# A change to a kernel

A Trainium2 kernel in raw Bass. Each change is traced through the code before it is run; then its result is given, and at the end why.

## The inputs

From the reference program:

~~~python
kernel_name = 'mk_prb_d1_jaxref_r8_b2efb3'
~~~

The reference program's inputs, by name, type and shape:

~~~text
L0_attn_x: float32 [8, 1024, 128]
L0_attn_ln_w: float32 [128]
L0_attn_ln_b: float32 [128]
L0_attn_W_in: float32 [772, 128]
L0_attn_conv_w: float32 [512, 4]
L0_attn_conv_b: float32 [512]
L0_attn_dt_bias: float32 [4]
L0_attn_A_log: float32 [4]
L0_attn_D: float32 [4]
L0_attn_rms_w: float32 [256]
L0_attn_W_out: float32 [128, 256]
L0_ffn_kernel_router_DE: float32 [128, 8]
L0_ffn_kernel_gating_EDF: float32 [8, 128, 256]
L0_ffn_kernel_up_EDF: float32 [8, 128, 256]
L0_ffn_kernel_down_EFD: float32 [8, 256, 128]
~~~

## The kernel

This version passes the check below. Parts that the changes do not touch are left out, as marked.

~~~python
from contextlib import ExitStack
import concourse.bass as bass
from concourse import mybir
F32 = mybir.dt.float32
F32R = mybir.dt.float32r
BF16 = mybir.dt.bfloat16
I32 = mybir.dt.int32
ALU = mybir.AluOpType
ACT = mybir.ActivationFunctionType
AX = mybir.AxisListType.X
P = 128
NB, SEQ, D = 8, 1024, 128
NT = NB * SEQ // P
NH, HD = 4, 64
DI = NH * HD
NS = 128
CONV = DI + 2 * NS
TAPS = 4
PADW = 4
SW = SEQ + PADW
GT = 512
GC = GT // P
NG = NB * SEQ // GT
SC = SEQ // P
NCT = CONV // P
NAT = NCT + DI // P
XT0, BT, CT, ZT0 = 0, 2, 3, 4
ORDER = (BT, CT, XT0, XT0 + 1, ZT0, ZT0 + 1)
HALO = TAPS - 1
E, F = 8, 256
K = 2
ROUTE = E + NH
PS = 2 * P
MP = K * NT * P // PS + E
ROW = D + 4
R = 4
EPS = 1e-5
EXP_FLOOR = -104.0
MASKED = -1.0e30
def program(nc, x, ln_w, ln_b, w_in_t, w_dt, conv_w, conv_b, dt_bias, a_log, d_skip, rms_w, w_out_t,
            router, gate_w, up_w, down_w, out):
    ctx = ExitStack()
    with ctx:
        def sb(name, shape, dt=F32):
            return ctx.enter_context(nc.sbuf_tensor(name, shape, dt))
        def sem(name):
            return ctx.enter_context(nc.semaphore(name))
        bank = [ctx.enter_context(nc.psum_tensor(f"bank{i}", [P, 512], F32)) for i in range(8)]
        slots_d = nc.dram_tensor("slots_d", (MP * PS, ROW), F32, kind="Internal").ap()
        moe_d = nc.dram_tensor("moe_d", (K * NT * P, D), F32, kind="Internal").ap()
        cs_d = nc.dram_tensor("cs_d", (2, NT * NH * P), F32, kind="Internal").ap()
        ncs_d = nc.dram_tensor("ncs_d", (2 * NH, NT, P), F32, kind="Internal").ap()
        x_sb = sb("x_sb", [P, NT, D])
        xw_hi = sb("xw_hi", [P, NB * SW], F32R)
        xw_lo = sb("xw_lo", [P, NB * SW], F32R)
        act = sb("act", [P, 2 * NAT * GT])
        raw = sb("raw", [P, NAT * GT])
# ... lines 58 to 80 left out
        mean, var, r1, q_in, sq2, r12, nm, t_a, t_b, ssq, nmr1 = (tok[:, i, :] for i in range(11))
# ... lines 82 to 91 left out
        xdt = sb("xdt", [P, 2, DI])
# ... lines 93 to 95 left out
        y_sb = sb("y_sb", [P, 2, DI])
        yd_sb = sb("yd_sb", [P, DI])
        yg = sb("yg", [P, 2, DI])
        sq = sb("sq", [P, 2, DI])
        state = sb("state", [P, DI])
        state_k = sb("state_k", [P, DI])
        rows = sb("rows", [P, R, K, ROW])
        slot_st = sb("slot_st", [P, R, K], I32)
        w_raw, wo_raw = act[:, 2048:2816], act[:, 2816:3072].rearrange("p (j d) -> p j d", j=2)
        proj = raw[:, 0:NCT * (HALO + GT)].rearrange("p (i n) -> p i n", i=NCT)
        route_sb = raw[:, 2048:2048 + NT * ROUTE].rearrange("p (t c) -> p t c", c=ROUTE)
        xn2 = [m_sb[:, u, :] for u in range(2)]
        xt_g = [l_sb[:, u, :] for u in range(2)]
# ... lines 109 to 120 left out
        eid_f = raw[:, 1220:1220 + MP]
        tokid = raw[:, 1360:1360 + NT].bitcast(I32)
        rev_i = raw[:, 1424:1432].bitcast(I32)
        ddr0 = raw[:, 1440:1440 + 2 * NH * P // 2]
        ym = [raw[:, r * 2 * D:(r + 1) * 2 * D] for r in range(R)]
        ht = [raw[:, (2 * R + u * 4) * P:(2 * R + u * 4 + 4) * P] for u in range(2)]
        gu_sb = act[:, 0:E * 2 * F]
        dn_sb = act[:, E * 2 * F:E * 2 * F + 2 * E * D]
        ld_w, ld_moe_w, st_zero, st_cs, st_out = (sem(n) for n in ("ld_w", "ld_moe_w", "st_zero", "st_cs", "st_out"))
        scatters = sem("scatters")
        ld_x = [sem(f"ld_x{i}") for i in range(8)]
        ld_dd = [sem(f"ld_dd{i}") for i in range(2)]
        scat = [sem(f"scat{i}") for i in range(R)]
        ld_slot = [sem(f"ld_slot{i}") for i in range(R)]
        st_moe = [sem(f"st_moe{i}") for i in range(R)]
        ld_sum = [sem(f"ld_sum{i}") for i in range(2)]
        st_sum = [sem(f"st_sum{i}") for i in range(2)]
        pool_chain, consts, w_hi_done, wdt_done, lnb_done, dtb_ps, wdve_done = (sem(n) for n in (
            "pool_chain", "consts", "w_hi_done", "wdt_done", "lnb_done", "dtb_ps", "wdve_done"))
        dve_chain, act_chain = sem("dve_chain"), sem("act_chain")
        var_done, sq_r1, q_done, sq_q, norm_done = (sem(n) for n in ("var_done", "sq_r1", "q_done", "sq_q", "norm_done"))
        a_xn, a_tp, a_xt, a_xw, a_hi, a_lo, a_rt, a_rs = (sem(n) for n in (
            "a_xn", "a_tp", "a_xt", "a_xw", "a_hi", "a_lo", "a_rt", "a_rs"))
# ... lines 144 to 148 left out
        proj_ps, proj_done, halo_done, tap0_done, taps_done, silu_done, gate_silu = (sem(n) for n in (
            "proj_ps", "proj_done", "halo_done", "tap0_done", "taps_done", "silu_done", "gate_silu"))
        (dd_done, l_done, front_done, b_done, m_done, xdt_done, xde_done, mid_done, yo_done, y_done, keep_done,
         state_done, yt_done, skip_done, gate_done, sq_done, o_done, o_kept, row_done, xn_done) = (sem(n) for n in (
            "dd_done", "l_done", "front_done", "b_done", "m_done", "xdt_done", "xde_done", "mid_done", "yo_done",
            "y_done", "keep_done", "state_done", "yt_done", "skip_done", "gate_done", "sq_done", "o_done", "o_kept",
            "row_done", "xn_done"))
        (xt_done, xts_done, gu_done, silu_m, h_done, ht_done, hts_done, id_done, out_done, ym_done) = (
            sem(n) for n in ("xt_done", "xts_done", "gu_done", "silu_m", "h_done", "ht_done", "hts_done", "id_done",
                             "out_done", "ym_done"))
        ms_done, rms_sq, rms_done, resid_done, moe_sum, part_done, total_done = (sem(n) for n in (
            "ms_done", "rms_sq", "rms_done", "resid_done", "moe_sum", "part_done", "total_done"))
        def heads_b(t, n):
            return t[:, n, :].unsqueeze(2).broadcast_to([P, NH, HD])
        def by_head(t):
            return t.rearrange("p (h c) -> p h c", h=NH)
        def tile_ix(nn):
            return bass.ds(nn, 1)
        def heads_b2(t, nn):
            return t[:, tile_ix(nn), :].rearrange("p a h -> p (a h)").unsqueeze(2).broadcast_to([P, NH, HD])
        def store_sum(sp, k):
            sp.wait_ge(total_done, k + 1)
            o = (k % 2) * 3072
            sp.dma_start(out[:, 8 * k:8 * k + 8, :].rearrange("p t d -> p (t d)"), act[:, o:o + 1024])\
                .then_inc(st_sum[k % 2], 16)
        block = ctx.enter_context(nc.Block())
        def over_sequences(eng, body):
            body(0)
            with eng.Fori(1, NB - 1) as b:
                body(b)
            body(NB - 1)
        def over_pairs(eng, stages):
            lags = [lag for _, lag in stages]
            lo = 1 + -(-max(lags) // R)
            hi = (MP + min(lags)) // R
            def turn(m, checked):
                for r in range(R):
                    for fn, lag in stages:
                        if not checked or 0 <= m * R + r - lag < MP:
                            fn(m + (r - lag) // R, (r - lag) % R)
            for m in range(lo):
                turn(m, True)
            with eng.Fori(lo, hi) as m:
                turn(m, False)
            for m in range(hi, -(-(MP + max(lags)) // R)):
                turn(m, True)
        def is_first(m):
            return isinstance(m, int) and m <= 0
        def is_last(b):
            return isinstance(b, int) and b == NB - 1
        def group_act(g):
            return act[:, (g % 2) * NAT * GT:(g % 2 + 1) * NAT * GT].rearrange("p (t n) -> p t n", n=GT)
        def in_group(j):
            return slice((j % GC) * P, (j % GC + 1) * P)
        @block.sync
        def _(sp):
            for i in range(8):
                sp.dma_start(x_sb[:, 8 * i:8 * i + 8, :], x[:, 8 * i:8 * i + 8, :]).then_inc(ld_x[i], 16)
            for dst, src in ((cols[:, 0:1], ln_w), (cols[:, 1:2], ln_b), (cols[:, 2:6], conv_b), (cols[:, 6:8], d_skip),
                             (cols[:, 8:10], rms_w), (w_raw, w_in_t), (wdt_sb[:, :], w_dt), (rdt_w[:, 0:E], router),
                             (wo_raw, w_out_t), (dtb_in, dt_bias.broadcast_to([P, NH])),
                             (alog_in, a_log.broadcast_to([P, NH])), (taps[:, :, :], conv_w)):
                sp.dma_start(dst, src).then_inc(ld_w, 16)
            sp.wait_ge(consts, 1)
            for i in range(8):
                n = MP * PS // P // 8
                sp.dma_start(slots_d[i * n * P:(i + 1) * n * P, :].rearrange("(t p) c -> p t c", p=P),
                             rows[:, 0, 0, :].unsqueeze(1).broadcast_to([P, n, ROW])).then_inc(st_zero, 16)
            sp.wait_ge(csp_done, 4)
            for hl in range(2):
                sp.dma_start(cs_d[hl].rearrange("(k p l) -> p k l", p=P, l=P),
                             csp[:, hl, :, :].bitcast(F32)).then_inc(st_cs, 16)
                for k in range(2):
                    nt = NT // 2
                    for h in range(NH):
                        sp.dma_start(ncs_d[hl * NH + h, k * nt:(k + 1) * nt, :],
                                     csp[h:P:NH, 2 + hl, k, :].bitcast(F32)).then_inc(st_cs, 16)
            sp.wait_ge(st_cs, 16 * 2 * (1 + 2 * NH))
            sp.wait_ge(wdve_done, 1)
            def dd_loads(b):
                for i in range(SC // 2):
                    if not (is_first(b) and i < 2):
                        sp.wait_ge(dd_done, b * SC + 2 * i - 2)
                    n = b * SC + 2 * i
                    sp.dma_start(dd_l[0:8, i % 2, :, :].bitcast(F32), ncs_d[:, bass.ds(n, 2), :])\
                        .then_inc(ld_dd[i % 2], 16)
                    sp.dma_start(dd_r[8:10, i % 2, :].bitcast(F32), cs_d[:, bass.ds(n * NH * P, 2 * NH * P)])\
                        .then_inc(ld_dd[i % 2], 16)
            over_sequences(sp, dd_loads)
            sp.wait_ge(gate_done, NT)
            sp.wait_ge(mid_done, NT)
            sp.dma_start(gu_sb.rearrange("p (e g f) -> p e g f", e=E, g=2)[:, :, 0, :],
                         gate_w.rearrange("e d f -> d e f")).then_inc(ld_moe_w, 16)
            sp.dma_start(gu_sb.rearrange("p (e g f) -> p e g f", e=E, g=2)[:, :, 1, :],
                         up_w.rearrange("e d f -> d e f")).then_inc(ld_moe_w, 16)
            sp.dma_start(dn_sb.rearrange("p (j d) -> p j d", d=D),
                         down_w.rearrange("e (j p) d -> p (e j) d", p=P)).then_inc(ld_moe_w, 16)
            for r in range(R):
                sp.wait_ge(scat[r], 16 * K * NT // R)
            def slot_load(m, r):
                if not is_first(m):
                    sp.wait_ge(id_done, (m - 1) * R + r + 1)
                sp.dma_start(rows[:, r, :, :], slots_d[bass.ds((m * R + r) * PS, PS), :]
                             .rearrange("(p c) v -> p c v", c=2)).then_inc(ld_slot[r], 16)
            over_pairs(sp, [(slot_load, 0)])
            for r in range(R):
                sp.wait_ge(st_moe[r], 16 * 2 * MP // R)
            for k in range(8):
                if k >= 2:
                    sp.wait_ge(st_sum[k % 2], 16 * (k // 2))
                    sp.wait_ge(total_done, k - 1)
                o = (k % 2) * 3072
                sp.dma_start(act[:, o:o + 1024], x[:, 8 * k:8 * k + 8, :].rearrange("p t d -> p (t d)"))\
                    .then_inc(ld_sum[k % 2], 16)
                for c in range(K):
                    sp.dma_start(act[:, o + 1024 * (c + 1):o + 1024 * (c + 2)].rearrange("p (t d) -> p t d", d=D),
                                 moe_d[(c * NT + 8 * k) * P:(c * NT + 8 * k + 8) * P, :]
                                 .rearrange("(t p) d -> p t d", p=P)).then_inc(ld_sum[k % 2], 16)
                if k >= 1:
                    store_sum(sp, k - 1)
            store_sum(sp, 7)
            for u in range(2):
                sp.wait_ge(st_sum[u], 16 * 4)
        @block.gpsimd
        def _(pool):
            n = [0]
            def chain(ins):
                n[0] += 1
                ins.then_inc(pool_chain, 1)
                pool.wait_ge(pool_chain, n[0])
# ... lines 279 to 303 left out
            pool.wait_ge(norm_done, 2)
            pool.wait_ge(st_zero, 16 * 8)
            pool.wait_ge(slots_done, 1)
            def inputs_to_end(nn, u):
                pool.wait_ge(xdt_done, nn + 1)
                nc.gpsimd.tensor_tensor(by_head(xde[:, u, :]), by_head(xdt[:, u, :]), heads_b2(e_end, nn),
                                        ALU.mult).then_inc(xde_done, 1)
            def prepare_rows(b, j):
# ... lines 312 to 315 left out
                nc.gpsimd.tensor_copy(rows[:, r, :, D:D + 2],
                                      meta[:, tile_ix(nn), :, :].rearrange("p a k v -> p (a k) v")).then_inc(row_done, 1)
                nc.gpsimd.tensor_copy(slot_st[:, r, :],
                                      slot_i[:, tile_ix(nn), :].rearrange("p a k -> p (a k)")).then_inc(row_done, 1)
                pool.wait_ge(xn_done, nn + 1)
                pool.sem_inc(scatters, 1)
                nc.gpsimd.tensor_copy(rows[:, r, 1, 0:D], rows[:, r, 0, 0:D]).then_inc(row_done, 1)
                pool.wait_ge(row_done, 3 * (nn + 1))
                pool.sem_inc(scatters, 1)
            def scatter(r, c):
                nc.gpsimd.indirect_dma_start(
                    out=slots_d, out_offset=bass.IndirectOffsetOnAxis(ap=slot_st[:, r, c:c + 1], axis=0),
                    in_=rows[:, r, c, :], in_offset=None).then_inc(scat[r], 16)
# ... lines 329 to 342 left out
            def moe_scatter(m, r):
                pool.wait_ge(id_done, m * R + r + 1)
                pool.wait_ge(ym_done, m * R + r + 1)
                pool.sem_inc(scatters, 1)
                for c in range(2):
                    nc.gpsimd.indirect_dma_start(
                        out=moe_d, out_offset=bass.IndirectOffsetOnAxis(ap=slot_st[:, r, c:c + 1], axis=0),
                        in_=ym[r][:, c * D:(c + 1) * D], in_offset=None,
                        bounds_check=K * NT * P - 1, oob_is_err=False).then_inc(st_moe[r], 16)
            over_pairs(pool, [(moe_scatter, 0)])
            for k in range(8):
                o = (k % 2) * 3072
                pool.wait_ge(ld_sum[k % 2], 48 * (k // 2 + 1))
                nc.gpsimd.tensor_tensor(act[:, o + 1024:o + 2048], act[:, o + 1024:o + 2048],
                                        act[:, o + 2048:o + 3072], ALU.add).then_inc(moe_sum, 1)
        @block.scalar
        def _(act_e):
            A = nc.scalar.activation
            n = [0]
            def chain(ins):
                n[0] += 1
                ins.then_inc(act_chain, 1)
                act_e.wait_ge(act_chain, n[0])
# ... lines 366 to 368 left out
            A(sq2, q_in, ACT.Sqrt).then_inc(sq_q, 1)
            act_e.wait_ge(ld_w, 16 * 12)
            A(a_pos, alog_in, ACT.Exp).then_inc(a_exp, 1)
            A(w_hi[:, :], w_raw, ACT.Copy).then_inc(w_hi_done, 1)
            for i in range(2):
                A(wo_sb[:, i, :], wo_raw[:, i, :], ACT.Copy, scale=rms_c[:, i:i + 1]).then_inc(w_hi_done, 1)
            def group(it):
                for u in range(2):
                    g = it * 2 + u
                    act_e.wait_ge(a_tp, g + 1)
                    if not is_first(it):
                        act_e.wait_ge(a_rt, g - 1)
                        act_e.wait_ge(a_lo, g - 1)
                    A(xt_g[u], bank[u][:, :], ACT.Copy).then_inc(a_xt, 1)
                    A(xwf[u], bank[u][:, :], ACT.Identity, bias=lnb_c, scale=lnw_c).then_inc(a_xw, 1)
                    act_e.wait_ge(sq_q, 1)
                    act_e.wait_ge(a_xw, g + 1)
                    A(xw_hi[:, bass.ds(it * SW + PADW + u * GT, GT)], xwf[u], ACT.Copy).then_inc(a_hi, 1)
            group(0)
            with act_e.Fori(1, NB) as it:
                group(it)
            act_e.wait_ge(dabs, 1)
            A(th[2], th[1], ACT.Exp, scale=-1.0).then_inc(dexp, 1)
            act_e.wait_ge(cs_copied, 2)
            A(e_cs[:, :, :], cs_sb[:, :, :], ACT.Exp).then_inc(e_done, 1)
# ... lines 394 to 402 left out
            act_e.wait_ge(norm_done, 2)
            act_e.wait_ge(st_zero, 16 * 8)
            act_e.wait_ge(slots_done, 1)
            act_e.wait_ge(eid_done, 1)
            def keep_proj(g6, i, par):
                act_e.wait_ge(proj_ps, g6 + i + 1)
                t = ORDER[i]
                A(proj[:, t, HALO:] if t < NCT else group_act(par)[:, t, :], bank[0][:, :], ACT.Copy)\
                    .then_inc(proj_done, 1)
            def tap0(g6, i, par):
                act_e.wait_ge(proj_done, g6 + i + 1)
                t = ORDER[i]
                A(group_act(par)[:, t, :], proj[:, t, HALO:], ACT.Identity, bias=cb_c[:, t:t + 1],
                  scale=taps[:, t, HALO:]).then_inc(tap0_done, 1)
            def halo(g, par):
                src = proj[:, :, GT:] if par else xw_hi[:, 0:HALO].bitcast(F32).unsqueeze(1).broadcast_to([P, NCT, HALO])
                A(proj[:, :, 0:HALO], src, ACT.Copy).then_inc(halo_done, 1)
                act_e.wait_ge(halo_done, g + 1)
            def silu(g, par):
                act_e.wait_ge(taps_done, (g + 1) * NCT * HALO)
                act_e.wait_ge(proj_done, (g + 1) * NAT)
                conv, gate = (act[:, (par * NAT + t) * GT:(par * NAT + t + n) * GT]
                              for t, n in ((0, NCT), (NCT, NAT - NCT)))
                A(conv, conv, ACT.Silu).then_inc(silu_done, 1)
                A(gate, gate, ACT.Silu).then_inc(gate_silu, 1)
            def decays(nn, u):
                act_e.wait_ge(dd_done, nn + 1)
                A(l_sb[:, u, :], bank[2][:, :], ACT.Exp).then_inc(l_done, 1)
# ... lines 431 to 437 left out
            def row(nn, r, uses):
                act_e.wait_ge(norm_done, 2)
                if uses is not None:
                    act_e.wait_ge(scat[r], 16 * K * uses)
                t = tile_ix(nn)
                A(rows[:, r, 0, 0:D], x_sb[:, t, :].rearrange("p a d -> p (a d)"), ACT.Identity,
                  bias=nmr1[:, t], scale=r1[:, t]).then_inc(xn_done, 1)
            def keep_out(nn):
                act_e.wait_ge(norm_done, 2)
                act_e.wait_ge(o_done, nn + 1)
                act_e.wait_ge(xn_done, nn + 1)
                A(x_sb[:, tile_ix(nn), :].rearrange("p a d -> p (a d)"), bank[7][:, 0:D], ACT.Copy)
                A(ssq[:, tile_ix(nn)], bank[7][:, D:D + 1], ACT.Copy).then_inc(o_kept, 1)
            def square(nn, u):
                act_e.wait_ge(gate_done, nn + 1)
                A(sq[:, u, :], yg[:, u, :], ACT.Square).then_inc(sq_done, 1)
            def sequence(b):
# ... lines 455 to 474 left out
                        tap0(g6, 2, 1 - g)
                    row(nn, j % R, None if first and j < R else b * 2 + j // R)
                    if more and q < 3:
                        keep_proj(g6, 2 * q + 1, 1 - g)
                    if more and q < 2:
                        tap0(g6, 2 * q + 1, 1 - g)
            over_sequences(act_e, sequence)
            keep_out(NT - 4)
            keep_out(NT - 3)
            for n_ in (NT - 2, NT - 1):
                square(n_, n_ % 2)
            for n_ in (NT - 2, NT - 1):
                keep_out(n_)
            act_e.wait_ge(ms_done, 1)
            A(t_b, t_a, ACT.Sqrt).then_inc(rms_sq, 1)
            def silu_pair(m, r):
                act_e.wait_ge(gu_done, m * R + r + 1)
                for c in range(2):
                    a = A(l_sb[:, r % 2, c * F:(c + 1) * F], bank[2 + 2 * (r % 2) + c][:, 0:F], ACT.Silu)
                a.then_inc(silu_m, 1)
            def hidden_keep(m, r):
                act_e.wait_ge(ht_done, m * R + r + 1)
                A(ht[r % 2], bank[6 + r % 2][:, :], ACT.Copy).then_inc(hts_done, 1)
            over_pairs(act_e, [(silu_pair, 1), (hidden_keep, 2)])
            act_e.wait_ge(rms_done, 1)
            for k in range(8):
                act_e.wait_ge(ld_sum[k % 2], 48 * (k // 2 + 1))
                for i in range(8):
                    t, o = 8 * k + i, (k % 2) * 3072 + i * D
                    A(act[:, o:o + D], act[:, o:o + D], ACT.Identity, bias=nmr1[:, t:t + 1],
                      scale=r12[:, t:t + 1]).then_inc(resid_done, 1)
        @block.tensor
        def _(pe):
            mm = nc.tensor.matmul
            pe.wait_ge(lnb_done, 1)
            mm(bank[7][:, 0:NH], lnb_b[:, :], wdt_sb[:, :], start=True, stop=True).then_inc(dtb_ps, 1)
            pe.wait_ge(wdt_done, 1)
            pe.wait_ge(consts, 2)
# ... lines 513 to 534 left out
            mm(bank[7][:, 0:256], upper[:, :], adt, start=True, stop=True)
            mm(bank[7][:, 256:512], ones[:, :], adt, start=True, stop=True).then_inc(cs_ps, 1)
            pe.wait_ge(cs_copied, 2)
            csf = cs_sb[:, :, :].rearrange("p t h -> p (t h)")
# ... lines 539 to 542 left out
            mm(bank[4][:, :], strict_b[:, :], ohf, start=True, stop=True)
            mm(bank[5][:, :], ones_b[:, :], ohf, start=True, stop=True).then_inc(rank_ps, 1)
            pe.wait_ge(wdve_done, 1)
            pe.wait_ge(w_hi_done, 3)
            for done in (a_hi, a_xt, a_xw, a_rs):
                pe.wait_ge(done, NG)
            pe.wait_ge(a_lo, NG)
            def project(b, half, g6, i):
                if not (isinstance(g6, int) and g6 + i < 1):
# ... lines 552 to 558 left out
            def exponents(b, j):
                nn, pr, o = b * SC + j, (j // 2) % 2, j % 2
                pe.wait_ge(ld_dd[pr], 32 * (b * 2 + j // 4 + 1))
                if not (is_first(b) and j < 1):
                    pe.wait_ge(l_done, nn)
                mm(bank[2][:, :], dd_l[:, pr, o, :], dd_r[:, pr, o * NH * P:(o + 1) * NH * P], start=True, stop=False)
                mm(bank[2][:, :], ident_b[:, :], mask_b[:, :].unsqueeze(1).broadcast_to([P, NH, P]),
                   start=False, stop=True).then_inc(dd_done, 1)
            def front(b, j):
                if j % GC == 0:
                    pe.wait_ge(silu_done, b * 2 + j // GC + 1)
                ab, cs, fb = group_act(j // GC), in_group(j), bank[3 + j % 2]
                mm(fb[:, 0:P], ab[:, BT, cs], ab[:, CT, cs], start=True, stop=True)
                for i, t in enumerate((XT0, XT0 + 1, BT)):
                    tp = nc.tensor.transpose(fb[:, (i + 1) * P:(i + 2) * P], ab[:, t, cs], ident[:, :])
                tp.then_inc(front_done, 1)
            def middle(b, j):
# ... lines 576 to 584 left out
                if j:
                    mm(bank[5][:, DI:2 * DI], group_act(j // GC)[:, CT, in_group(j)], state[:, :], start=True, stop=True)
                mm(bank[6][:, 0:DI], b_sb[:, u, :], xde[:, u, :], start=True, stop=True).then_inc(mid_done, 1)
            def turn_y(nn, u, early):
                pe.wait_ge(y_done, nn + 1)
                if not early:
                    pe.wait_ge(skip_done, nn)
                for c in range(2):
                    tp = nc.tensor.transpose(bank[1][:, c * P:(c + 1) * P], y_sb[:, u, c * P:(c + 1) * P], ident[:, :])
                tp.then_inc(yt_done, 1)
            def project_out(nn, u, early):
                pe.wait_ge(sq_done, nn + 1)
                if not early:
                    pe.wait_ge(o_kept, nn)
                for c in range(2):
                    mm(bank[7][:, 0:D], yg[:, u, c * P:(c + 1) * P], wo_sb[:, c, :], start=(c == 0), stop=(c == 1))
                for c in range(2):
                    m = mm(bank[7][:, D:D + 1], sq[:, u, c * P:(c + 1) * P], ones[:, 0:1], start=(c == 0),
                           stop=(c == 1))
                m.then_inc(o_done, 1)
# ... lines 605 to 632 left out
            over_sequences(pe, sequence)
            project_out(NT - 3, (NT - 3) % 2, False)
            turn_y(NT - 1, (NT - 1) % 2, False)
            project_out(NT - 2, (NT - 2) % 2, False)
            project_out(NT - 1, (NT - 1) % 2, False)
            pe.wait_ge(o_kept, NT)
            pe.wait_ge(ld_moe_w, 48)
            def expert(m, r):
                return pe.value_load(eid[0:1, bass.ds(m * R + r, 1)], min_val=0, max_val=E - 1)
            def gate_up(m, r):
                ex = expert(m, r)
                pe.wait_ge(xts_done, m * R + r + 1)
                for c in range(2):
                    gu = mm(bank[2 + 2 * (r % 2) + c][:, :], xdt[:, r % 2, c * P:(c + 1) * P],
                            gu_sb[:, bass.ds(ex * (2 * F), 2 * F)], start=True, stop=True)
                gu.then_inc(gu_done, 1)
            def turn_x(m, r):
                pe.wait_ge(ld_slot[r], 16 * (m + 1))
                for c in range(2):
                    tp = nc.tensor.transpose(bank[0][:, c * P:(c + 1) * P], rows[:, r, c, 0:D], ident[:, :])
                tp.then_inc(xt_done, 1)
            def turn_h(m, r):
                pe.wait_ge(h_done, m * R + r + 1)
                for i in range(4):
                    tp = nc.tensor.transpose(bank[6 + r % 2][:, i * P:(i + 1) * P], m_sb[:, r % 2, i * P:(i + 1) * P],
                                             ident[:, :])
                tp.then_inc(ht_done, 1)
            def down(m, r):
                ex = expert(m, r)
                pe.wait_ge(hts_done, m * R + r + 1)
                if not (is_first(m) and r < 1):
                    pe.wait_ge(ym_done, m * R + r)
                for c in range(2):
                    for f in range(2):
                        o = mm(bank[1][:, c * D:(c + 1) * D], ht[r % 2][:, (2 * c + f) * P:(2 * c + f + 1) * P],
                               dn_sb[:, bass.ds(ex * (2 * D) + f * D, D)], start=(f == 0), stop=(f == 1))
                o.then_inc(out_done, 1)
            over_pairs(pe, [(gate_up, 1), (turn_x, 0), (turn_h, 2), (down, 3)])
        @block.vector
        def _(dve):
            V = nc.vector
            n = [0]
            def chain(ins):
                n[0] += 1
                ins.then_inc(dve_chain, 1)
                dve.wait_ge(dve_chain, n[0])
# ... lines 679 to 693 left out
            chain(V.tensor_scalar(var, var, 1.0 / D, None, ALU.mult))
            V.tensor_scalar(t_a, var, EPS, None, ALU.add).then_inc(var_done, 1)
            dve.wait_ge(sq_r1, 1)
            chain(V.reciprocal(r1, t_b))
# ... lines 698 to 701 left out
            chain(V.reciprocal(r12, sq2))
            V.tensor_tensor(nmr1, nm, r1, ALU.mult).then_inc(norm_done, 1)
            V.tensor_tensor(r12, r12, r1, ALU.mult).then_inc(norm_done, 1)
            dve.wait_ge(norm_done, 2)
            dve.wait_ge(ld_w, 16 * 12)
            chain(V.memset(lnb_b[:, :], 1.0))
            V.tensor_scalar(lnb_b[:, :], lnb_b[:, :], lnb_c, None, ALU.mult).then_inc(lnb_done, 1)
# ... lines 709 to 716 left out
            for i in range(2):
                for a in range(2):
                    last = V.tensor_copy(dd_r[0:8, i, a * NH * P:(a + 1) * NH * P], ddr0[0:8, :])
            last.then_inc(wdve_done, 1)
            V.tensor_copy(rev, rev_i)
            V.tensor_copy(iota_f, iota_r)
# ... lines 723 to 750 left out
            def over_tok(c):
                return c.unsqueeze(1).broadcast_to([P, NT, NH])
# ... lines 753 to 785 left out
            def over_e(c):
                return c.unsqueeze(2).broadcast_to([P, NT, E])
            def over_t(c):
                return c.unsqueeze(1).broadcast_to([P, NT, E])
# ... lines 790 to 848 left out
            def other_taps(g, par, lo, hi):
                for n_ in range(lo, hi):
# ... lines 851 to 856 left out
                    V.scalar_tensor_tensor(out=group_act(par)[:, t, :], in0=proj[:, t, k:k + GT],
                                           scalar=taps[:, t, k:k + 1], in1=group_act(par)[:, t, :],
                                           op0=ALU.mult, op1=ALU.add).then_inc(taps_done, 1)
            def by_token(b, j, fill):
                nn, u = b * SC + j, j % 2
                fb = bank[3 + u]
                dve.wait_ge(front_done, nn + 1)
                V.tensor_tensor(by_head(xdt[:, u, :]), by_head(fb[:, P:P + DI]), heads_b2(dts, nn),
                                ALU.mult).then_inc(xdt_done, 1)
                V.tensor_copy(b_sb[:, u, :], fb[:, 3 * P:4 * P]).then_inc(b_done, 1)
                fill()
                dve.wait_ge(l_done, nn + 1)
                V.tensor_tensor(m_sb[:, u, :].rearrange("p (h l) -> p h l", h=NH),
                                l_sb[:, u, :].rearrange("p (h l) -> p h l", h=NH),
                                fb[:, 0:P].unsqueeze(1).broadcast_to([P, NH, P]), ALU.mult).then_inc(m_done, 1)
            def outputs(b, j):
                nn, u, later = b * SC + j, j % 2, b * (SC - 1) + j
                dve.wait_ge(mid_done, nn + 1)
                if j:
                    if not (is_first(b) and j == 1):
                        dve.wait_ge(y_done, nn)
                    V.tensor_tensor(by_head(yo_sb[:, :]), by_head(bank[5][:, DI:2 * DI]), heads_b2(e_cs, nn),
                                    ALU.mult).then_inc(yo_done, 1)
                    dve.wait_ge(keep_done, later)
                    V.tensor_tensor(state[:, :], state_k[:, :], bank[6][:, 0:DI], ALU.add).then_inc(state_done, 1)
                    dve.wait_ge(yo_done, later)
                    V.tensor_tensor(y_sb[:, u, :], yo_sb[:, :], bank[5][:, 0:DI], ALU.add).then_inc(y_done, 1)
                else:
                    V.tensor_copy(state[:, :], bank[6][:, 0:DI]).then_inc(state_done, 1)
                    V.tensor_copy(y_sb[:, u, :], bank[5][:, 0:DI]).then_inc(y_done, 1)
            def skip(nn, j):
                ab, cs = group_act(j // GC), in_group(j)
                dve.wait_ge(yt_done, nn + 1)
                if not (isinstance(nn, int) and nn < 1):
                    dve.wait_ge(gate_done, nn)
                for c in range(2):
                    sk = V.scalar_tensor_tensor(out=yd_sb[:, c * P:(c + 1) * P], in0=ab[:, XT0 + c, cs],
                                                scalar=ds_c[:, c:c + 1], in1=bank[1][:, c * P:(c + 1) * P],
                                                op0=ALU.mult, op1=ALU.add)
                sk.then_inc(skip_done, 1)
            def gate(nn, j, group):
                ab, cs, u = group_act(j // GC), in_group(j), j % 2
                dve.wait_ge(skip_done, nn + 1)
                if j % GC == 0:
                    dve.wait_ge(gate_silu, group + 1)
                V.tensor_tensor(yg[:, u, :].rearrange("p (c l) -> p c l", c=2),
                                yd_sb[:, :].rearrange("p (c l) -> p c l", c=2), ab[:, ZT0:ZT0 + 2, cs],
                                ALU.mult).then_inc(gate_done, 1)
            FILL = (((0, 0), (0, 0), (0, 1), (1, 3)),
                    ((3, 4), (4, 5), (5, 6), (6, 7)),
# ... lines 907 to 914 left out
                    def fill(place):
                        if not (last and g == 1):
                            other_taps(b * 2 + g + 1, 1 - g, *FILL[q][place])
# ... lines 918 to 924 left out
                    if not (first and j < 2):
                        gate(nn - 2, (j - 2) % SC, b * 2 + (j - 2) // GC)
                    fill(1)
                    if not (last and j == SC - 1):
                        by_token(b, j + 1, lambda: fill(2))
                    fill(3)
            over_sequences(dve, sequence)
            outputs(NB - 1, SC - 1)
            for n_ in (NT - 2, NT - 1):
                skip(n_, n_ % SC)
                gate(n_, n_ % SC, NG - 1)
            dve.wait_ge(o_kept, NT)
            V.tensor_scalar(t_a, ssq, 1.0 / DI, EPS, ALU.mult, ALU.add).then_inc(ms_done, 1)
            dve.wait_ge(rms_sq, 1)
            chain(V.reciprocal(var, t_b))
            V.tensor_scalar(r12, r1, 1.0, None, ALU.add).then_inc(rms_done, 1)
            for r in range(R):
                dve.wait_ge(scat[r], 16 * K * NT // R)
            def x_keep(m, r):
                dve.wait_ge(xt_done, m * R + r + 1)
                V.tensor_copy(xdt[:, r % 2, :], bank[0][:, 0:PS]).then_inc(xts_done, 1)
            def destination(m, r):
                if not is_first(m):
                    dve.wait_ge(st_moe[r], 16 * 2 * m)
                V.tensor_copy(slot_st[:, r, :], rows[:, r, :, D]).then_inc(id_done, 1)
            def hidden(m, r):
                dve.wait_ge(silu_m, m * R + r + 1)
                for c in range(2):
                    h = V.scalar_tensor_tensor(out=m_sb[:, r % 2, c * F:(c + 1) * F],
                                               in0=l_sb[:, r % 2, c * F:(c + 1) * F],
                                               scalar=rows[:, r, c, D + 1:D + 2],
                                               in1=bank[2 + 2 * (r % 2) + c][:, F:2 * F], op0=ALU.mult, op1=ALU.mult)
                h.then_inc(h_done, 1)
            def y_keep(m, r):
                dve.wait_ge(out_done, m * R + r + 1)
                V.tensor_copy(ym[r], bank[1][:, 0:2 * D]).then_inc(ym_done, 1)
            over_pairs(dve, [(y_keep, 4), (x_keep, 0), (hidden, 1), (destination, 1)])
            for k in range(8):
                o = (k % 2) * 3072
                for i in range(8):
                    t = 8 * k + i
                    dve.wait_ge(resid_done, t + 1)
                    V.scalar_tensor_tensor(out=act[:, o + i * D:o + (i + 1) * D], in0=x_sb[:, t, :],
                                           scalar=var[:, t:t + 1], in1=act[:, o + i * D:o + (i + 1) * D],
                                           op0=ALU.mult, op1=ALU.add).then_inc(part_done, 1)
                dve.wait_ge(part_done, 8 * (k + 1))
                dve.wait_ge(moe_sum, k + 1)
                V.tensor_tensor(act[:, o:o + 1024], act[:, o:o + 1024], act[:, o + 1024:o + 2048], ALU.add)\
                    .then_inc(total_done, 1)
def kernel(**inputs):
    import numpy as np
    import concourse.bacc as bacc
    from concourse.bass_utils import run_bass_kernel_spmd
    a = {k.removeprefix("L0_"): np.asarray(v) for k, v in inputs.items()}
    xi = a["attn_x"]
    w_in = a["attn_W_in"]
    arrays = {
        "x": xi.reshape(NT, P, D).transpose(1, 0, 2),
        "ln_w": a["attn_ln_w"].reshape(D, 1),
        "ln_b": a["attn_ln_b"].reshape(D, 1),
        "w_in_t": w_in[:DI + CONV].T,
        "w_dt": w_in[DI + CONV:].T,
        "conv_w": a["attn_conv_w"].reshape(NCT, P, TAPS).transpose(1, 0, 2),
        "conv_b": a["attn_conv_b"].reshape(NCT, P).T,
        "dt_bias": a["attn_dt_bias"].reshape(1, NH),
        "a_log": a["attn_A_log"].reshape(1, NH),
        "d_skip": np.repeat(a["attn_D"], HD).reshape(2, P).T,
        "rms_w": a["attn_rms_w"].reshape(2, P).T,
        "w_out_t": a["attn_W_out"].T.reshape(2, P, D).transpose(1, 0, 2),
        "router": a["ffn_kernel_router_DE"],
        "gate_w": a["ffn_kernel_gating_EDF"],
        "up_w": a["ffn_kernel_up_EDF"],
        "down_w": a["ffn_kernel_down_EFD"],
    }
    nc = bacc.Bacc("TRN2", target_bir_lowering=False, num_devices=1)
    feeds, args = {}, []
    for name, v in arrays.items():
        v = np.ascontiguousarray(v)
        feeds[f"in_{name}"] = v
        args.append(nc.dram_tensor(f"in_{name}", v.shape, mybir.dt.from_np(v.dtype), kind="ExternalInput").ap())
    args.append(nc.dram_tensor("out_0", (P, NT, D), F32, kind="ExternalOutput").ap())
    program(nc, *args)
    r = run_bass_kernel_spmd(nc, [feeds], core_ids=[0])
    got = r.results[0]["out_0"]
    return np.ascontiguousarray(got.transpose(1, 0, 2)).reshape(NB, SEQ, D)
~~~

## The check

Each version is built for the chip and then run in the instruction-level simulator with its race detector on. The run must end, and the outputs must be finite and agree with the reference within bounds. A version can fail by a data race, a semaphore race, a deadlock, NaN or inf, wrong values, a read of memory that it has not written, or a refusal by the build. The simulator fills memory that was never written with NaN and refuses most reads of bytes that still belong to an earlier tile. The race detector takes semaphore waits and drains, with what follows from them, as order. Queue order serves between TensorE's matmuls and transposes, except in the row-tile case below; on another engine it does not order a compute instruction's write after an earlier compute instruction's read, whatever the distance. It also counts as data races, when nothing orders them, two engines on one PSUM bank and 32-partition quadrant, reads included; two matmuls from different row tiles of one tiling mode into one bank and quadrant; and two Pool instructions in which different Q7 cores both read or both write the same 16 partitions, the cores being counted from each operand's start partition. A wait on an engine's compute instruction covers its earlier compute instructions. Most reads of SBUF or PSUM bytes last written under another tensor's name are refused, padding included.

## Change 1, to the kernel above

~~~diff
--- before.py
+++ after.py
@@ -34,6 +34,7 @@
 MP = K * NT * P // PS + E
 ROW = D + 4
 R = 4
+TURN0, TURN1 = 2, MP // R
 EPS = 1e-5
 EXP_FLOOR = -104.0
 MASKED = -1.0e30
@@ -99,6 +100,8 @@
         sq = sb("sq", [P, 2, DI])
         state = sb("state", [P, DI])
         state_k = sb("state_k", [P, DI])
+        x_hi = sb("x_hi", [P, 2, PS], F32R)
+        x_lo = sb("x_lo", [P, 2, PS], F32R)
         rows = sb("rows", [P, R, K, ROW])
         slot_st = sb("slot_st", [P, R, K], I32)
         w_raw, wo_raw = act[:, 2048:2816], act[:, 2816:3072].rearrange("p (j d) -> p j d", j=2)
@@ -124,17 +127,21 @@
         ddr0 = raw[:, 1440:1440 + 2 * NH * P // 2]
         ym = [raw[:, r * 2 * D:(r + 1) * 2 * D] for r in range(R)]
         ht = [raw[:, (2 * R + u * 4) * P:(2 * R + u * 4 + 4) * P] for u in range(2)]
-        gu_sb = act[:, 0:E * 2 * F]
-        dn_sb = act[:, E * 2 * F:E * 2 * F + 2 * E * D]
-        ld_w, ld_moe_w, st_zero, st_cs, st_out = (sem(n) for n in ("ld_w", "ld_moe_w", "st_zero", "st_cs", "st_out"))
+        gu_raw = [raw[:, i * 1024:(i + 1) * 1024] for i in range(3)] + [act[:, 0:1024]]
+        gu_hi, gu_lo = xw_hi[:, 0:E * 2 * F], xw_lo[:, 0:E * 2 * F]
+        dn_sb = act[:, 1024:1024 + 2 * E * D]
+        x_again = [act[:, 3072 + r * D:3072 + (r + 1) * D] for r in range(R)]
+        y_ch = [[t[:, o + c * 1024:o + (c + 1) * 1024].rearrange("p (t d) -> p t d", d=D) for c in range(K)]
+                for t, o in ((act, 0), (act, 2048), (act, 4096), (raw, 0))]
+        ld_w, ld_moe_w, ld_moe_w2, st_zero, st_cs, st_out = (sem(n) for n in ("ld_w", "ld_moe_w", "ld_moe_w2", "st_zero", "st_cs", "st_out"))
         scatters = sem("scatters")
         ld_x = [sem(f"ld_x{i}") for i in range(8)]
         ld_dd = [sem(f"ld_dd{i}") for i in range(2)]
         scat = [sem(f"scat{i}") for i in range(R)]
         ld_slot = [sem(f"ld_slot{i}") for i in range(R)]
         st_moe = [sem(f"st_moe{i}") for i in range(R)]
-        ld_sum = [sem(f"ld_sum{i}") for i in range(2)]
-        st_sum = [sem(f"st_sum{i}") for i in range(2)]
+        ld_again = [sem(f"ld_again{i}") for i in range(R)]
+        ld_sum = [sem(f"ld_sum{i}") for i in range(8)]
         pool_chain, consts, w_hi_done, wdt_done, lnb_done, dtb_ps, wdve_done = (sem(n) for n in (
             "pool_chain", "consts", "w_hi_done", "wdt_done", "lnb_done", "dtb_ps", "wdve_done"))
         dve_chain, act_chain = sem("dve_chain"), sem("act_chain")
@@ -156,8 +163,9 @@
         (xt_done, xts_done, gu_done, silu_m, h_done, ht_done, hts_done, id_done, out_done, ym_done) = (
             sem(n) for n in ("xt_done", "xts_done", "gu_done", "silu_m", "h_done", "ht_done", "hts_done", "id_done",
                              "out_done", "ym_done"))
-        ms_done, rms_sq, rms_done, resid_done, moe_sum, part_done, total_done = (sem(n) for n in (
-            "ms_done", "rms_sq", "rms_done", "resid_done", "moe_sum", "part_done", "total_done"))
+        gu_hi_done, gu_lo_done, xhi_done = sem("gu_hi_done"), sem("gu_lo_done"), sem("xhi_done")
+        ms_done, rms_sq, rms_done, resid_done, x_summed, moe_sum, total_done = (sem(n) for n in (
+            "ms_done", "rms_sq", "rms_done", "resid_done", "x_summed", "moe_sum", "total_done"))
         def heads_b(t, n):
             return t[:, n, :].unsqueeze(2).broadcast_to([P, NH, HD])
         def by_head(t):
@@ -166,31 +174,28 @@
             return bass.ds(nn, 1)
         def heads_b2(t, nn):
             return t[:, tile_ix(nn), :].rearrange("p a h -> p (a h)").unsqueeze(2).broadcast_to([P, NH, HD])
-        def store_sum(sp, k):
-            sp.wait_ge(total_done, k + 1)
-            o = (k % 2) * 3072
-            sp.dma_start(out[:, 8 * k:8 * k + 8, :].rearrange("p t d -> p (t d)"), act[:, o:o + 1024])\
-                .then_inc(st_sum[k % 2], 16)
         block = ctx.enter_context(nc.Block())
         def over_sequences(eng, body):
             body(0)
             with eng.Fori(1, NB - 1) as b:
                 body(b)
             body(NB - 1)
-        def over_pairs(eng, stages):
-            lags = [lag for _, lag in stages]
-            lo = 1 + -(-max(lags) // R)
-            hi = (MP + min(lags)) // R
+        def over_pairs(eng, stages, beside=()):
             def turn(m, checked):
                 for r in range(R):
                     for fn, lag in stages:
                         if not checked or 0 <= m * R + r - lag < MP:
                             fn(m + (r - lag) // R, (r - lag) % R)
-            for m in range(lo):
+                    if not checked:
+                        for fn in beside:
+                            fn(m - TURN0, r)
+            lags = [lag for _, lag in stages]
+            assert (TURN1 - TURN0) * R == NT and 0 <= min(lags) and max(lags) <= R
+            for m in range(TURN0):
                 turn(m, True)
-            with eng.Fori(lo, hi) as m:
+            with eng.Fori(TURN0, TURN1) as m:
                 turn(m, False)
-            for m in range(hi, -(-(MP + max(lags)) // R)):
+            for m in range(TURN1, -(-(MP + max(lags)) // R)):
                 turn(m, True)
         def is_first(m):
             return isinstance(m, int) and m <= 0
@@ -235,14 +240,17 @@
                     sp.dma_start(dd_r[8:10, i % 2, :].bitcast(F32), cs_d[:, bass.ds(n * NH * P, 2 * NH * P)])\
                         .then_inc(ld_dd[i % 2], 16)
             over_sequences(sp, dd_loads)
+            def gate_up_load(dst, e, n, signal):
+                for g, w in enumerate((gate_w, up_w)):
+                    sp.dma_start(dst.rearrange("p (e g f) -> p e g f", e=n, g=2)[:, :, g, :],
+                                 w[e:e + n].rearrange("e d f -> d e f")).then_inc(signal, 16)
+            sp.wait_ge(taps_done, NG * NCT * HALO)
+            gate_up_load(raw[:, 0:3072], 0, 6, ld_moe_w)
+            sp.wait_ge(gate_done, NT - GC)
+            gate_up_load(act[:, 0:1024], 6, 2, ld_moe_w2)
+            sp.dma_start(dn_sb.rearrange("p (j d) -> p j d", d=D),
+                         down_w.rearrange("e (j p) d -> p (e j) d", p=P)).then_inc(ld_moe_w2, 16)
             sp.wait_ge(gate_done, NT)
-            sp.wait_ge(mid_done, NT)
-            sp.dma_start(gu_sb.rearrange("p (e g f) -> p e g f", e=E, g=2)[:, :, 0, :],
-                         gate_w.rearrange("e d f -> d e f")).then_inc(ld_moe_w, 16)
-            sp.dma_start(gu_sb.rearrange("p (e g f) -> p e g f", e=E, g=2)[:, :, 1, :],
-                         up_w.rearrange("e d f -> d e f")).then_inc(ld_moe_w, 16)
-            sp.dma_start(dn_sb.rearrange("p (j d) -> p j d", d=D),
-                         down_w.rearrange("e (j p) d -> p (e j) d", p=P)).then_inc(ld_moe_w, 16)
             for r in range(R):
                 sp.wait_ge(scat[r], 16 * K * NT // R)
             def slot_load(m, r):
@@ -250,25 +258,26 @@
                     sp.wait_ge(id_done, (m - 1) * R + r + 1)
                 sp.dma_start(rows[:, r, :, :], slots_d[bass.ds((m * R + r) * PS, PS), :]
                              .rearrange("(p c) v -> p c v", c=2)).then_inc(ld_slot[r], 16)
-            over_pairs(sp, [(slot_load, 0)])
+            def load_next(m, r):
+                sp.wait_ge(x_summed, m * R + r + 1)
+                sp.dma_start(x_again[r], x[:, bass.ds((m * R + r + R) % NT, 1), :].rearrange("p a d -> p (a d)"))\
+                    .then_inc(ld_again[r], 16)
+            for r in range(R):
+                sp.dma_start(x_again[r], x[:, r, :]).then_inc(ld_again[r], 16)
+            over_pairs(sp, [(slot_load, 0)], [load_next])
             for r in range(R):
                 sp.wait_ge(st_moe[r], 16 * 2 * MP // R)
             for k in range(8):
-                if k >= 2:
-                    sp.wait_ge(st_sum[k % 2], 16 * (k // 2))
-                    sp.wait_ge(total_done, k - 1)
-                o = (k % 2) * 3072
-                sp.dma_start(act[:, o:o + 1024], x[:, 8 * k:8 * k + 8, :].rearrange("p t d -> p (t d)"))\
-                    .then_inc(ld_sum[k % 2], 16)
+                if k >= 4:
+                    sp.wait_ge(total_done, k - 3)
                 for c in range(K):
-                    sp.dma_start(act[:, o + 1024 * (c + 1):o + 1024 * (c + 2)].rearrange("p (t d) -> p t d", d=D),
+                    sp.dma_start(y_ch[k % 4][c],
                                  moe_d[(c * NT + 8 * k) * P:(c * NT + 8 * k + 8) * P, :]
-                                 .rearrange("(t p) d -> p t d", p=P)).then_inc(ld_sum[k % 2], 16)
-                if k >= 1:
-                    store_sum(sp, k - 1)
-            store_sum(sp, 7)
-            for u in range(2):
-                sp.wait_ge(st_sum[u], 16 * 4)
+                                 .rearrange("(t p) d -> p t d", p=P)).then_inc(ld_sum[k], 16)
+            for k in range(8):
+                sp.wait_ge(total_done, k + 1)
+                sp.dma_start(out[:, 8 * k:8 * k + 8, :], x_sb[:, 8 * k:8 * k + 8, :]).then_inc(st_out, 16)
+            sp.wait_ge(st_out, 16 * 8)
         @block.gpsimd
         def _(pool):
             n = [0]
@@ -351,10 +360,8 @@
                         bounds_check=K * NT * P - 1, oob_is_err=False).then_inc(st_moe[r], 16)
             over_pairs(pool, [(moe_scatter, 0)])
             for k in range(8):
-                o = (k % 2) * 3072
-                pool.wait_ge(ld_sum[k % 2], 48 * (k // 2 + 1))
-                nc.gpsimd.tensor_tensor(act[:, o + 1024:o + 2048], act[:, o + 1024:o + 2048],
-                                        act[:, o + 2048:o + 3072], ALU.add).then_inc(moe_sum, 1)
+                pool.wait_ge(ld_sum[k], 32)
+                nc.gpsimd.tensor_tensor(y_ch[k % 4][0], y_ch[k % 4][0], y_ch[k % 4][1], ALU.add).then_inc(moe_sum, 1)
         @block.scalar
         def _(act_e):
             A = nc.scalar.activation
@@ -478,7 +485,16 @@
                         keep_proj(g6, 2 * q + 1, 1 - g)
                     if more and q < 2:
                         tap0(g6, 2 * q + 1, 1 - g)
+                    if last and g == 1 and q:
+                        weights_high(q - 1)
+            def weights_high(i):
+                if i < 3:
+                    act_e.wait_ge(ld_moe_w, 32)
+                else:
+                    act_e.wait_ge(ld_moe_w2, 48)
+                A(gu_hi[:, i * 1024:(i + 1) * 1024], gu_raw[i], ACT.Copy).then_inc(gu_hi_done, 1)
             over_sequences(act_e, sequence)
+            weights_high(3)
             keep_out(NT - 4)
             keep_out(NT - 3)
             for n_ in (NT - 2, NT - 1):
@@ -495,14 +511,15 @@
             def hidden_keep(m, r):
                 act_e.wait_ge(ht_done, m * R + r + 1)
                 A(ht[r % 2], bank[6 + r % 2][:, :], ACT.Copy).then_inc(hts_done, 1)
-            over_pairs(act_e, [(silu_pair, 1), (hidden_keep, 2)])
-            act_e.wait_ge(rms_done, 1)
-            for k in range(8):
-                act_e.wait_ge(ld_sum[k % 2], 48 * (k // 2 + 1))
-                for i in range(8):
-                    t, o = 8 * k + i, (k % 2) * 3072 + i * D
-                    A(act[:, o:o + D], act[:, o:o + D], ACT.Identity, bias=nmr1[:, t:t + 1],
-                      scale=r12[:, t:t + 1]).then_inc(resid_done, 1)
+            def y_keep(m, r):
+                act_e.wait_ge(out_done, m * R + r + 1)
+                A(ym[r], bank[1][:, 0:2 * D], ACT.Copy).then_inc(ym_done, 1)
+            def residual(m, r):
+                act_e.wait_ge(rms_done, 1)
+                act_e.wait_ge(ld_again[r], 16 * (m + 1))
+                t = tile_ix(m * R + r)
+                A(x_again[r], x_again[r], ACT.Identity, bias=nmr1[:, t], scale=r12[:, t]).then_inc(resid_done, 1)
+            over_pairs(act_e, [(y_keep, 4), (silu_pair, 1), (hidden_keep, 2)], [residual])
         @block.tensor
         def _(pe):
             mm = nc.tensor.matmul
@@ -636,15 +653,16 @@
             project_out(NT - 2, (NT - 2) % 2, False)
             project_out(NT - 1, (NT - 1) % 2, False)
             pe.wait_ge(o_kept, NT)
-            pe.wait_ge(ld_moe_w, 48)
+            pe.wait_ge(gu_lo_done, 1)
             def expert(m, r):
                 return pe.value_load(eid[0:1, bass.ds(m * R + r, 1)], min_val=0, max_val=E - 1)
             def gate_up(m, r):
                 ex = expert(m, r)
                 pe.wait_ge(xts_done, m * R + r + 1)
                 for c in range(2):
-                    gu = mm(bank[2 + 2 * (r % 2) + c][:, :], xdt[:, r % 2, c * P:(c + 1) * P],
-                            gu_sb[:, bass.ds(ex * (2 * F), 2 * F)], start=True, stop=True)
+                    for a, (xs, w) in enumerate(((x_hi, gu_hi), (x_hi, gu_lo), (x_lo, gu_hi))):
+                        gu = mm(bank[2 + 2 * (r % 2) + c][:, :], xs[:, r % 2, c * P:(c + 1) * P],
+                                w[:, bass.ds(ex * (2 * F), 2 * F)], start=(a == 0), stop=(a == 2))
                 gu.then_inc(gu_done, 1)
             def turn_x(m, r):
                 pe.wait_ge(ld_slot[r], 16 * (m + 1))
@@ -928,11 +946,20 @@
                     if not (last and j == SC - 1):
                         by_token(b, j + 1, lambda: fill(2))
                     fill(3)
+                    if last and g == 1 and q:
+                        weights_low(q - 1)
+            def weights_low(i):
+                dve.wait_ge(gu_hi_done, i + 1)
+                c = slice(i * 1024, (i + 1) * 1024)
+                w = V.tensor_tensor(gu_lo[:, c], gu_raw[i], gu_hi[:, c].bitcast(F32), ALU.subtract)
+                if i == 3:
+                    w.then_inc(gu_lo_done, 1)
             over_sequences(dve, sequence)
             outputs(NB - 1, SC - 1)
             for n_ in (NT - 2, NT - 1):
                 skip(n_, n_ % SC)
                 gate(n_, n_ % SC, NG - 1)
+            weights_low(3)
             dve.wait_ge(o_kept, NT)
             V.tensor_scalar(t_a, ssq, 1.0 / DI, EPS, ALU.mult, ALU.add).then_inc(ms_done, 1)
             dve.wait_ge(rms_sq, 1)
@@ -942,7 +969,10 @@
                 dve.wait_ge(scat[r], 16 * K * NT // R)
             def x_keep(m, r):
                 dve.wait_ge(xt_done, m * R + r + 1)
-                V.tensor_copy(xdt[:, r % 2, :], bank[0][:, 0:PS]).then_inc(xts_done, 1)
+                V.tensor_copy(x_hi[:, r % 2, :], bank[0][:, 0:PS]).then_inc(xhi_done, 1)
+                dve.wait_ge(xhi_done, m * R + r + 1)
+                V.tensor_tensor(x_lo[:, r % 2, :], bank[0][:, 0:PS], x_hi[:, r % 2, :].bitcast(F32), ALU.subtract)\
+                    .then_inc(xts_done, 1)
             def destination(m, r):
                 if not is_first(m):
                     dve.wait_ge(st_moe[r], 16 * 2 * m)
@@ -955,22 +985,18 @@
                                                scalar=rows[:, r, c, D + 1:D + 2],
                                                in1=bank[2 + 2 * (r % 2) + c][:, F:2 * F], op0=ALU.mult, op1=ALU.mult)
                 h.then_inc(h_done, 1)
-            def y_keep(m, r):
-                dve.wait_ge(out_done, m * R + r + 1)
-                V.tensor_copy(ym[r], bank[1][:, 0:2 * D]).then_inc(ym_done, 1)
-            over_pairs(dve, [(y_keep, 4), (x_keep, 0), (hidden, 1), (destination, 1)])
+            def residual(m, r):
+                dve.wait_ge(resid_done, m * R + r + 1)
+                t = tile_ix(m * R + r)
+                xt = x_sb[:, t, :].rearrange("p a d -> p (a d)")
+                V.scalar_tensor_tensor(out=xt, in0=xt, scalar=var[:, t], in1=x_again[r], op0=ALU.mult, op1=ALU.add)\
+                    .then_inc(x_summed, 1)
+            over_pairs(dve, [(x_keep, 0), (hidden, 1), (destination, 1)], [residual])
             for k in range(8):
-                o = (k % 2) * 3072
-                for i in range(8):
-                    t = 8 * k + i
-                    dve.wait_ge(resid_done, t + 1)
-                    V.scalar_tensor_tensor(out=act[:, o + i * D:o + (i + 1) * D], in0=x_sb[:, t, :],
-                                           scalar=var[:, t:t + 1], in1=act[:, o + i * D:o + (i + 1) * D],
-                                           op0=ALU.mult, op1=ALU.add).then_inc(part_done, 1)
-                dve.wait_ge(part_done, 8 * (k + 1))
+                dve.wait_ge(x_summed, NT)
                 dve.wait_ge(moe_sum, k + 1)
-                V.tensor_tensor(act[:, o:o + 1024], act[:, o:o + 1024], act[:, o + 1024:o + 2048], ALU.add)\
-                    .then_inc(total_done, 1)
+                V.tensor_tensor(x_sb[:, 8 * k:8 * k + 8, :], x_sb[:, 8 * k:8 * k + 8, :],
+                                y_ch[k % 4][0], ALU.add).then_inc(total_done, 1)
 def kernel(**inputs):
     import numpy as np
     import concourse.bacc as bacc
~~~

### Trace

1. Diff, in order.
 - Constants: TURN0=2, TURN1=MP//R. MP = 2·64·128/256+8 = 72, so TURN1=18.
 - New x_hi and x_lo, F32R.
 - Aliases: gu_raw in raw and act; gu_hi/gu_lo in xw_hi/xw_lo[0:4096]; dn_sb = act[1024:3072]; x_again[r] = act[3072+128r : +128]; y_ch at act 0, 2048, 4096 and raw 0.
 - Semaphores ld_moe_w2, ld_again[4], ld_sum[8], gu_hi_done, gu_lo_done, xhi_done, x_summed.
 - over_pairs gains `beside`.
 - SP: early weight loads, `load_next`, new final loads and stores.
 - Pool: sum on y_ch.
 - ScalarE: weights_high, y_keep moved here, residual beside.
 - PE: three F32R matmuls per `c` in gate_up, waiting gu_lo_done.
 - DVE: weights_low, x_keep split, y_keep removed, residual in x_sb.

2. Loop shape. (18-2)·4 = 64 = NT, so the assert holds. Static turns are m=0,1; Fori covers m=2..17; static m=18 carries lags 1 to 4 (pairs 68..71 by lag). `fn(m - TURN0, r)` gives tiles 0..63 once each. Closed.

3. Does the early load overwrite live proj? It writes raw[0:3072] after `taps_done` ≥ 16·4·3 = 192. The taps of group 15 are issued in the first half of sequence 7 (`if not (last and g == 1)`), so proj has no later printed writer or reader. tap0 also reads proj; other_taps' waits are partly left out, but those taps accumulate onto tap0's output. No printed line contradicts the order. The raw aliases among the unprinted lines stay unjudged.

4. Is act[0:3072] free at gate_done 60? That is group 14. Gate of tile 59 follows skip, yt_done 60, y_done 60 and mid_done 60, so PE's reads of its half are over. The same chain at 64 replaces the removed `mid_done` wait before x_again is loaded. Closed.

5. Are gu_hi and gu_lo safe in xw? E·2·F = 4096 of 8224 columns; sequence 7 starts at 7·1028 = 7196. halo reads xw_hi[0:3] at par 0, last for group 14, and waits halo_done before weights_high. Both tensors are F32R, the operand types match in the matmuls, and DVE reads gu_hi after `gu_hi_done` i+1. PE waits gu_lo_done, which follows gu_hi_done 4, which follows ld_moe_w2 48 (three DMAs). That also covers dn_sb.

6. Cycle among weights? SP's last dd load needs dd_done 60, reached at j=3 of the last sequence; taps are finished in that half. ScalarE waits ld_moe_w at q=1 of the next half, and DVE's weights_low comes at the end of its matching iteration. gate_done 60 comes at DVE iteration 61, before ScalarE needs weights_high(3). No cycle in the printed lines.

7. x_keep: x_hi posts xhi_done, DVE waits, x_lo posts xts_done. turn_x(p+1) into bank 0 follows gate_up(p), which waits xts_done p+1, so both bank reads are finished. x_hi reuse: xt_done p+1 follows gate_up(p-1) on PE, so the slot used by p-2 is free. Three matmuls accumulate with start on the first and stop on the third, 512 columns in one bank. Closed.

8. y_keep on ScalarE: what guards ym[r] against Pool's scatter of pair p-4? Formerly DVE's own `dve.wait_ge(st_moe[r], 16 * 2 * m)` in destination(p), at turn p+1, stood before y_keep(p) at turn p+4. Now ScalarE needs a path from it. For a middle pair p=30: down(30) on PE follows gate_up(32), which waits xts_done 33, posted by DVE at turn 32, after destination(30) at turn 31. Ordered. For p=70: turn_h(71) precedes down(70) and waits h_done 72, posted at turn 72, after destination(70). Ordered.

9. The last pair, p=71: gate_up(73) and turn_h(73) do not exist. down(71) rests on h_done 72, posted by hidden(71), which DVE issues before destination(71) in the same turn. destination(71) is the one waiting st_moe[3] ≥ 32·17 = 544, pair 67's scatter. No later DVE signal reaches ScalarE or PE before `A(ym[r], bank[1][:, 0:2 * D]...)`. Pool's DMA reading ym[3] for pair 67 and ScalarE's write for pair 71 therefore have no order. This is a race.

10. Residual chain: residual tile n waits ld_again[r] ≥ 16(m+1); the initial load gives 16 and load_next(m) gives the next. DVE waits resid_done n+1, writes x_sb, and posts x_summed; SP waits x_summed n+1 before overwriting x_again[r]. x_sb tiles were filled by keep_out, and var is made by a chained reciprocal. ScalarE waits rms_done before reading r12. The loop is ordered inside itself.

11. Its last trip: load_next(15, r) has index (60+r+4)%64 = r, so four surplus DMAs write act[3072:3584] after x_summed 61..64. They raise ld_again[r] to 16·17 = 272, while the highest wait anywhere is 16·16 = 256. Is that region reused? y_ch[1][1] = act[2048+1024 : 4096] = act[3072:4096], loaded by SP at k=1. Between them SP waits only for slot loads' id_done and `st_moe`, and neither follows from ld_again[3]'s 17th completion. The Trainium skill's DMA page says two DMAs through the same engine or queue are unordered, and only the completion semaphore orders them. So the last surplus load's write, to act[3456:3584], and y_ch[1][1]'s load are unordered, on every schedule. Pool's later read of y_ch[1][1] waits ld_sum[1], not ld_again.

12. Remaining places. y_ch[3] = raw[0:2048] over ym/ht: SP's st_moe waits cover the ym reads, and PE's ht reads precede out_done for pair 71. y_ch[0] and dn_sb: the same chain. k≥4 waits total_done k-3, which frees the slot. Pool waits ld_sum[k] 32 for two DMAs. Out stores wait total_done k+1, and st_out ends at 128. None of these adds a fault.

13. Weighing. Two missing orders are found: the last surplus x_again load against y_ch[1], and ScalarE's last ym write against pair 67's scatter. Both follow from program text, not from timing, and a detector working by semaphore order should report one of them. Values would probably be right in a benign run and nothing hangs, so the forecast is a data race.

Verdict before the run: it fails with a data race (chance of passing: 4 in 100).

### Result

The version failed with a data race.

~~~text
RaceCondition: Single-core race (core 0)
WRITE(raw) without proper synchronization with prior op READ(raw) that updates st_moe3 to 528, but this WRITE only waited on st_moe3 >= 512. The prior op is SDMA packets on SWDGE queue 0 (qPoolDynamic) engines 0,1,2,3,4,5,6,7,8,9,10,11,12,13,14,15 (#262 on engine 0).
Prior Instruction I-1164 :  PL DMACopy out=[dt.float32@moe_d_set:[[128, 16384], [1, 128]]] in=[dt.float32@raw_set+768:[[3072, 128], [1, 128]], dt.int32@slot_st_set+6:[[8, 128], [1, 1]], R[Pool_val_16383_1162]] queue=qPoolDynamic mode=Copy oob_is_err=False cce_op=AluOpType.bypass single_packet=False ant_dge_precooked=False  update:S[st_moe3]+=16
Current Instruction I-2198 : ACT Activation wait:S[out_done]>=72 out=[dt.float32@raw_set+768:[[3072, 128], [1, 256]]] in=[dt.float32@bank1_set:[[512, 128], [1, 256]], 0, 1, 0] func=ActivationFunctionType.Copy  update:S[ym_done]++1
~~~

## Trying a fix

Step 9 found it: I-2198 is ScalarE's `ym[3]` write for pair 71 (`out_done` 72); I-1164 is Pool's pair 67 scatter, raising `st_moe3` to 528, unordered after 512. `y_keep` must await 544 itself. Step 11's last surplus load likewise needs a wait for `ld_again` 272 before `y_ch`.

~~~diff
--- before.py
+++ after.py
@@ -268,4 +268,5 @@
             for r in range(R):
                 sp.wait_ge(st_moe[r], 16 * 2 * MP // R)
+                sp.wait_ge(ld_again[r], 16 * (NT // R + 1))
             for k in range(8):
                 if k >= 4:
@@ -513,4 +514,6 @@
                 A(ht[r % 2], bank[6 + r % 2][:, :], ACT.Copy).then_inc(hts_done, 1)
             def y_keep(m, r):
+                if not is_first(m):
+                    act_e.wait_ge(st_moe[r], 16 * 2 * m)
                 act_e.wait_ge(out_done, m * R + r + 1)
                 A(ym[r], bank[1][:, 0:2 * D], ACT.Copy).then_inc(ym_done, 1)
~~~

For pair 71, `16 * 2 * 17` gives 544, so both pair 67 scatters have finished reading `ym[3]`; the next increments follow `ym_done`, hence the new wait. Each `ld_again` receives 17 completions, exactly 272, before the buffer becomes `y_ch[1][1]`. No wait depends on a later scatter, so no cycle appears. The main risk is an order hidden in left-out lines that the first report masked, such as an alias of `raw`. Chance of passing: 88 in 100.

The patched version passed the check.

The run confirms that the two hunks together pass; the patched version was not run on a chip. The patch cures the reported fault: for pairs before 71 the `st_moe` wait repeats an order already there. No run tested the `ld_again` hunk alone. It makes every `y_ch` load wait, though the trailing `x_again` loads overlap only `y_ch[1][1]`. Those four surplus loads in `load_next` remain and could be removed.

## Why change 1 failed

What decides is the checker's rule that semaphore waits, with what follows from them, make order. The DMA page agrees: only the full completion increment shows that a DMA has finished.

In the starting kernel DVE ran both `destination` and `y_keep`, so the wait in the first guarded the write in the second. ScalarE inherited that guard only through later DVE signals; after `destination(71)` no such signal follows.

A late scatter on a chip could send pair 71's rows to pair 67's destinations; this was not run.

The trace in hindsight. The forecast was right. Step 9 decided it, and step 8 rightly clears pairs 30 and 70. Step 11's second race holds on recount. One slip there: between the first surplus load and the `y_ch` loads SP also waits for `x_summed` 62 to 64, but those do not follow from the last surplus load's completion either. The message does not show it, and no run isolated it; in the patched version SP waits for all 17 loads per place before it loads `y_ch`. Step 3 leans partly on the left-out `other_taps`.

To carry over. When a write moves to another engine, find the wait that guarded the buffer's reuse and follow it to the new engine for the last pair too, where the later stages that carried the order no longer run. For a prefetch loop, compare the loads issued with the highest completion wait before reusing the buffer.
